# A change to a kernel

A Trainium2 kernel in Tile for eight cores. Each change is traced through the code before it is run; then its result is given, and at the end why.

## The inputs

From the reference program:

~~~python
kernel_name = 'mk_flamingo_gated_d1_seqx_r4_231fa4'
~~~

The reference program's inputs, by name, type and shape, before any split over the cores:

~~~text
x: bfloat16 [8, 512, 256]
ctx_1024: bfloat16 [8, 512, 256]
g_xattn: bfloat16 [1]
g_ffn: bfloat16 [1]
L0_xattn_Wq: bfloat16 [256, 256]
L0_xattn_Wkv: bfloat16 [256, 512]
L0_xattn_Wout: bfloat16 [256, 256]
L0_xattn_bout: bfloat16 [256]
L0_ffn_w_red: bfloat16 [256, 16]
L0_ffn_wg: bfloat16 [8, 16]
L0_ffn_w1: bfloat16 [8, 256, 1024]
L0_ffn_b1: bfloat16 [8, 1024]
L0_ffn_w2: bfloat16 [8, 1024, 256]
L0_ffn_b2: bfloat16 [8, 256]
~~~

## The kernel

This version passes the check below. Parts that the changes do not touch are left out, as marked.

~~~python
import concourse.bass as bass
import concourse.tile as tile
from concourse import mybir
import concourse.bass_isa as bisa
from concourse.kernels.custom_comms.mesh import tile_mesh_allgather_device
F32 = mybir.dt.float32
BF = mybir.dt.bfloat16
F16 = mybir.dt.float16
I32 = mybir.dt.int32
ALU = mybir.AluOpType
ACTF = mybir.ActivationFunctionType
AX = mybir.AxisListType
ENG = mybir.EngineType
SAFE = 75.0
def input_shard_spec():
    b = (("core_a", "core_b", "hbm"), None, None)
    return {"x": b, "ctx_1024": b}
def kernel(tc, ins, outs):
    nc = tc.nc
    V, S, G, T = nc.vector, nc.scalar, nc.gpsimd, nc.tensor
    x_d = ins["x"].rearrange("o (j p) d -> p (o j) d", p=128)
    c_d = ins["ctx_1024"].rearrange("o (j p) d -> p (o j) d", p=128)
    from contextlib import ExitStack
    with ExitStack() as st:
        man = st.enter_context(ExitStack())
        man.enter_context(tc.manual_schedule(engines={ENG.PE, ENG.Activation, ENG.DVE, ENG.Pool}))
        cst = st.enter_context(tc.tile_pool(name="cst", bufs=1))
        wk = st.enter_context(tc.tile_pool(name="wk", bufs=1))
        psx = st.enter_context(ExitStack())
        ps = psx.enter_context(tc.tile_pool(name="ps", bufs=2, space=bass.MemoryType.PSUM))
        def big(name, dt=F32, shape=(128, 2, 512)):
            return ps.tile(list(shape), dt, name=name, tag="big", bufs=2)
        def one(name, dt=F32, shape=(128, 512)):
            return ps.tile(list(shape), dt, name=name, tag="one", bufs=3)
        x_sb = cst.tile([128, 4, 256], BF, name="x_sb")
        c_sb = cst.tile([128, 4, 256], BF, name="c_sb")
        wkv = cst.tile([128, 2, 512], BF, name="wkv")
        wq = cst.tile([128, 2, 256], BF, name="wq")
        wo = cst.tile([128, 2, 256], BF, name="wo")
        wred = cst.tile([128, 2, 16], BF, name="wred")
        wg = cst.tile([8, 16], BF, name="wg")
        b1 = cst.tile([128, 1024], BF, name="b1")
        b2 = cst.tile([128, 256], BF, name="b2")
        bo = cst.tile([128, 256], BF, name="bo")
        gx = cst.tile([128, 2], BF, name="gx")
        w1 = cst.tile([128, 8, 2, 1024], BF, name="w1")
        w2 = cst.tile([128, 8, 8, 256], BF, name="w2")
# ... lines 48 to 51 left out
        zz = wk.tile([128, 512], BF, name="zz")
        V.memset(zz[:], 0.0)
        idb = cst.tile([128, 128], BF, name="idb")
        V.memset(idb[:], 1.0)
        G.affine_select(out=idb[:], in_=idb[:], pattern=[[-1, 128]], compare_op=ALU.is_equal, fill=0.0, base=0, channel_multiplier=1)
        mhalf = cst.tile([128, 4], F32, name="mhalf")
        V.memset(mhalf[:], -0.5)
        warm = wk.tile([128, 1], F32, name="warm")
        S.activation(warm[:], mhalf[:, 0:1], ACTF.Exp)
        hme = cst.tile([128, 8, 128], BF, name="hme")
        V.memset(hme[:], 1.0)
        G.affine_select(out=hme[:], in_=hme[:], pattern=[[-16, 8], [0, 128]], compare_op=ALU.is_ge, fill=0.0, base=0, channel_multiplier=1)
        G.affine_select(out=hme[:], in_=hme[:], pattern=[[16, 8], [0, 128]], compare_op=ALU.is_ge, fill=0.0, base=15, channel_multiplier=-1)
        vaug = cst.tile([128, 8, 16, 17], BF, name="vaug")
        V.memset(vaug[:, :, :, 16:17], 1.0)
        cT = cst.tile([128, 2, 512], BF, name="cT")
        xT = cst.tile([128, 2, 512], BF, name="xT")
        xn = cst.tile([128, 4, 256], BF, name="xn")
        kT = cst.tile([128, 2, 1024], BF, name="kT")
        qT = cst.tile([128, 2, 512], BF, name="qT")
        QE = cst.tile([128, 2, 8, 512], BF, name="QE", tag="r16")
        mv4 = wk.tile([128, 4, 2], F32, name="mv4")
        st4 = wk.tile([128, 4, 6], F32, name="st4")
        rs4 = wk.tile([128, 4], F32, name="rs4")
        def ln1_stats(a, b):
            for j in range(a, b):
                V.bn_stats(out=st4[:, j], in_=x_sb[:, j])
            for j in range(a, b):
                V.bn_aggr(out=mv4[:, j], in_=st4[:, j])
            V.tensor_scalar(out=rs4[:, a:b], in0=mv4[:, a:b, 1], scalar1=1e-5, scalar2=None, op0=ALU.add)
            G.tensor_tensor(out=rs4[:, a:b], in0=rs4[:, a:b], in1=mhalf[:, a:b], op=ALU.pow)
        def ln1_norm(a, b):
            for j in range(a, b):
                V.tensor_scalar(out=xn[:, j], in0=x_sb[:, j], scalar1=mv4[:, j, 0:1], scalar2=rs4[:, j:j + 1], op0=ALU.subtract, op1=ALU.mult)
        def ln1_T(a, b):
            n = 128 * (b - a)
            p = one("ptx", BF, (128, 2, n))
            for j in range(a, b):
                for k in range(2):
                    T.transpose(p[:, k, 128 * (j - a):128 * (j - a) + 128], xn[:, j, 128 * k:128 * k + 128], idb[:])
            V.tensor_copy(xT[:, :, 128 * a:128 * b], p[:])
        def proj(dst, w, col, src, eng):
            n = src.shape[-1]
            p = one("pp")
            for k in range(2):
                T.matmul(p[:, 0:n], lhsT=w[:, k, col:col + 128], rhs=src[:, k], start=k == 0, stop=k == 1)
            if eng is S:
                S.copy(dst, p[:, 0:n])
            else:
                V.tensor_copy(dst, p[:, 0:n])
        def vproj(src, base, j0, m):
            p = one("pv")
            for jj in range(m):
                for k in range(2):
                    T.matmul(p[:, 256 * jj:256 * jj + 256], lhsT=src[:, k, 128 * (j0 + jj):128 * (j0 + jj) + 128], rhs=wkv[:, k, 256:512],
                             start=jj == 0 and k == 0, stop=k == 1, skip_group_check=True)
            V.tensor_copy(vaug[:, base:base + m, :, 0:16], p[:, 0:256 * m].rearrange("p (a h d) -> p a h d", a=m, h=16))
        def expand(a, b):
            for hf in range(2):
                for t in range(a, b):
                    V.tensor_tensor(
                        out=QE[:, hf, :, 128 * t:128 * t + 128],
                        in0=qT[:, hf, 128 * t:128 * t + 128].unsqueeze(1).to_broadcast([128, 8, 128]),
                        in1=hme[:],
                        op=ALU.mult,
                    )
        pf = big("pf")
        for i in range(6):
            T.matmul(pf[:, 0], lhsT=zz[:, 0:128], rhs=zz[:], start=True, stop=True)
        pt = big("pt", BF, (128, 2, 512))
        for j in range(4):
            for k in range(2):
                T.transpose(pt[:, k, 128 * j:128 * j + 128], c_sb[:, j, 128 * k:128 * k + 128], idb[:])
        for k in range(2):
            S.copy(cT[:, k], pt[:, k])
# ... lines 127 to 129 left out
        ln1_stats(1, 4)
        proj(kT[:, 0, 0:512], wkv, 0, cT, S)
        for hf in range(2):
            proj(qT[:, hf, 0:128], wq, 128 * hf, xT[:, :, 0:128], V)
        proj(kT[:, 1, 0:512], wkv, 128, cT, S)
        expand(0, 1)
        ln1_norm(1, 4)
        def prologue_rest():
            vproj(cT, 0, 0, 2)
            yield
            ln1_T(1, 4)
            vproj(cT, 2, 2, 2)
            yield
            for hf in range(2):
                proj(kT[:, hf, 512:640], wkv, 256 * 0 + 128 * hf, xT[:, :, 0:128], V)
            vproj(xT, 4, 0, 1)
            yield
            for hf in range(2):
                proj(qT[:, hf, 128:512], wq, 128 * hf, xT[:, :, 128:512], V)
                yield
            expand(1, 2)
            for hf in range(2):
                proj(kT[:, hf, 640:1024], wkv, 128 * hf, xT[:, :, 128:512], V)
                yield
            vproj(xT, 5, 1, 1)
            yield
            vproj(xT, 6, 2, 2)
            yield
            expand(2, 3)
            yield
            expand(3, 4)
        G.memset(b1[:], 0.0)
        G.memset(b2[:], 0.0)
        nc.sync.dma_start(out=wred[:], in_=ins["L0_ffn_w_red"][:, :].rearrange("(k p) f -> p k f", p=128))
        nc.sync.dma_start(out=wg[:], in_=ins["L0_ffn_wg"][:, :])
        nc.sync.dma_start(out=gx[:, 0:1], in_=ins["g_xattn"][:].partition_broadcast(128))
        nc.sync.dma_start(out=gx[:, 1:2], in_=ins["g_ffn"][:].partition_broadcast(128))
        nc.sync.dma_start(out=bo[:], in_=ins["L0_xattn_bout"][:].partition_broadcast(128))
        nc.sync.dma_start(out=wo[:], in_=ins["L0_xattn_Wout"][:, :].rearrange("(k p) f -> p k f", p=128))
        nc.sync.dma_start(out=b1[0:8, :], in_=ins["L0_ffn_b1"][:, :])
        nc.sync.dma_start(out=b2[0:8, :], in_=ins["L0_ffn_b2"][:, :])
        for e in range(8):
            nc.sync.dma_start(out=w1[:, e], in_=ins["L0_ffn_w1"][e].rearrange("(k p) f -> p k f", p=128))
            nc.sync.dma_start(out=w2[:, e], in_=ins["L0_ffn_w2"][e].rearrange("(k p) f -> p k f", p=128))
        idf = cst.tile([128, 128], F32, name="idf")
        idh = cst.tile([128, 128], F16, name="idh")
        G.memset(idf[:], 1.0)
        G.affine_select(out=idf[:], in_=idf[:], pattern=[[-1, 128]], compare_op=ALU.is_equal, fill=0.0, base=0, channel_multiplier=1)
        V.tensor_copy(idh[:], idb[:])
        ones = cst.tile([128, 128], BF, name="ones")
        G.memset(ones[:], 1.0)
        ut = cst.tile([128, 128], BF, name="ut")
        G.affine_select(out=ut[:], in_=ones[:], pattern=[[1, 128]], compare_op=ALU.is_gt, fill=0.0, base=0, channel_multiplier=-1)
        iota = cst.tile([128, 384], F16, name="iota")
        G.iota(iota[:], pattern=[[1, 384]], base=0, channel_multiplier=0, allow_small_or_imprecise_dtypes=True)
        pid4 = cst.tile([128, 4], F32, name="pid4")
        G.iota(pid4[:], pattern=[[128, 4]], base=0, channel_multiplier=1, allow_small_or_imprecise_dtypes=True)
        io8 = cst.tile([128, 8], F32, name="io8")
        G.iota(io8[:], pattern=[[1, 8]], base=0, channel_multiplier=0, allow_small_or_imprecise_dtypes=True)
        ec = cst.tile([128, 8], F32, name="ec")
        G.memset(ec[:], 2.718281828459045)
        attn_slow = cst.tile([128, 4, 256], BF, name="attn_slow")
        G.memset(attn_slow[:], 0.0)
        sqq = wk.tile([128, 2, 512], BF, name="sqq")
        sqk = wk.tile([128, 2, 1024], BF, name="sqk")
        flag_box = []
        def bound():
            for hf in range(2):
                V.tensor_tensor(out=sqk[:, hf], in0=kT[:, hf], in1=kT[:, hf], op=ALU.mult)
                V.tensor_tensor(out=sqq[:, hf], in0=qT[:, hf], in1=qT[:, hf], op=ALU.mult)
                yield
            yield
            pn = one("pn")
            n = 0
            for hf in range(2):
                for src, m in ((sqq, 4), (sqk, 8)):
                    for j in range(m):
                        c = (hf * 4 + j) * 8 if src is sqq else 64 + (hf * 8 + j) * 8
                        T.matmul(pn[:, c:c + 8], lhsT=src[:, hf, 128 * j:128 * j + 128], rhs=hme[:, :, 0], start=n == 0, stop=True, skip_group_check=True)
                        n += 1
            mx2 = wk.tile([128, 2], F32, name="mx2")
            V.reduce_max(out=mx2[:, 0:1], in_=pn[:, 0:64], axis=AX.X)
            V.reduce_max(out=mx2[:, 1:2], in_=pn[:, 64:192], axis=AX.X)
            yield
            pm = one("pm")
            for i in range(2):
                T.transpose(pm[0:1, 128 * i:128 * i + 128], mx2[:, i:i + 1], idf[:])
            mxa = wk.tile([1, 2], F32, name="mxa")
            V.reduce_max(out=mxa[:], in_=pm[0:1, 0:256].rearrange("p (a b) -> p a b", a=2), axis=AX.X)
            fl = wk.tile([1, 1], F32, name="fl")
            V.tensor_tensor(out=fl[:], in0=mxa[:, 0:1], in1=mxa[:, 1:2], op=ALU.mult)
            flb = wk.tile([128, 1], BF, name="flb")
            V.memset(flb[:], 0.0)
            V.tensor_scalar(out=flb[0:1, :], in0=fl[:], scalar1=(SAFE * 4.0) ** 2, scalar2=None, op0=ALU.is_gt)
            yield
            yield
            pf = one("pf")
            T.matmul(pf[:, 0:1], lhsT=ones[:], rhs=flb[:], start=True, stop=True)
            flag = wk.tile([128, 1], I32, name="flag")
            V.tensor_copy(flag[:], pf[:, 0:1])
            yield
            flag_box.append(flag)
        tg = wk.tile([128, 2], F32, name="tg")
        S.activation(tg[:], gx[:], ACTF.Tanh)
        xb = cst.tile([128, 4, 256], F32, name="xb")
        gc = cst.tile([128, 2, 9], F32, name="gc")
        gcs = cst.tile([128, 2, 2, 9], BF, name="gcs")
        wgo = cst.tile([128, 2, 2, 9], BF, name="wgo")
        base9 = cst.tile([128, 4, 9], F32, name="base9")
        def gating_weights():
            for j in range(4):
                V.scalar_tensor_tensor(out=xb[:, j], in0=bo[:], scalar=tg[:, 0:1], in1=x_sb[:, j], op0=ALU.mult, op1=ALU.add)
            pc = one("pc")
            for k in range(2):
                T.matmul(pc[:, 0:16], lhsT=ones[:], rhs=wred[:, k, :], start=k == 0, stop=k == 1)
            yield
            csum = wk.tile([128, 16], F32, name="csum")
            V.tensor_scalar(out=csum[:], in0=pc[:, 0:16], scalar1=1.0 / 256, scalar2=None, op0=ALU.mult)
            wrc = wk.tile([128, 2, 16], F32, name="wrc")
            for k in range(2):
                V.tensor_tensor(out=wrc[:, k], in0=wred[:, k], in1=csum[:], op=ALU.subtract)
            wgf = wk.tile([8, 16], F32, name="wgf")
            wsq = wk.tile([8, 16], F32, name="wsq")
            wss = wk.tile([8, 1], F32, name="wss")
            half8 = wk.tile([8, 1], F32, name="half8")
# ... lines 255 to 270 left out
            wgT = wk.tile([16, 384], F32, name="wgT")
# ... lines 272 to 286 left out
            woT = wk.tile([128, 2, 256], BF, name="woT")
            V.tensor_copy(woT[:], pwo[:])
            yield
            yield
            def times_gc(p, lhs):
                n = 0
                for k in range(2):
                    for w in range(2):
                        T.matmul(p, lhsT=lhs[:, k], rhs=gcs[:, w, k], start=n == 0, stop=n == 3)
                        n += 1
# ... lines 297 to 303 left out
            wgo_f = wk.tile([128, 2, 9], F32, name="wgo_f")
# ... lines 305 to 307 left out
            bb9 = wk.tile([128, 9], F32, name="bb9")
            for j in range(5):
# ... lines 310 to 313 left out
                xf = wk.tile([128, 2, 128], BF, name="xf", tag="xf", bufs=2)
# ... lines 315 to 318 left out
                if j == 0:
                    V.tensor_scalar(out=bb9[:], in0=pl[:, 0:9], scalar1=tg[:, 0:1], scalar2=None, op0=ALU.mult)
                else:
                    V.tensor_tensor(out=base9[:, j - 1], in0=pl[:, 0:9], in1=bb9[:], op=ALU.add)
                yield
        x1 = cst.tile([128, 4, 256], F32, name="x1")
        xn2 = cst.tile([128, 4, 256], BF, name="xn2")
        ol = cst.tile([128, 4, 16], BF, name="ol")
        sc = cst.tile([128, 4], F32, name="sc")
        ohT = cst.tile([128, 512], BF, name="ohT")
        G.memset(ohT[:], 0.0)
        mis = ps.tile([128, 6, 8], F32, name="mis", tag="mis", bufs=1)
        XA = cst.tile([128, 2, 768], BF, name="XA")
        G.memset(XA[:, :, 384:768], 0.0)
        XB = cst.tile([128, 2, 256], BF, name="XB")
        G.memset(XB[:, :, 128:256], 0.0)
        XR = cst.tile([128, 8, 2, 512], BF, name="XR")
        why = "counts and prefix counts of the 512 local tokens, made by this program"
        def load_regs(src, engines, lo, hi):
            _, v = nc.values_load_multi_w_load_instructions(src, engines=engines, min_val=lo, max_val=hi, skip_runtime_bounds_check_because=why)
            return v
        pos = cst.tile([128, 4], F32, name="pos")
        def slots(p_, j, dst):
            junk = wk.tile([128, 8], F32, name="junk", tag="junk", bufs=2)
            V.scalar_tensor_tensor(out=junk[:], in0=p_, scalar=1.0, in1=ol[:, j, 0:8], op0=ALU.mult, op1=ALU.mult, accum_out=dst)
        def post_a(qt, po):
            rc = wk.tile([128, 16, 1], F32, name="rc", tag="rc", bufs=2)
            V.reciprocal(out=rc[:], in_=po[:, :, 16:17])
            at = wk.tile([128, 256], BF, name="at", tag="at", bufs=2)
            V.tensor_tensor(out=at[:].rearrange("p (h d) -> p h d", h=16), in0=po[:, :, 0:16], in1=rc[:].to_broadcast([128, 16, 16]), op=ALU.mult)
            return at
        def post_b(qt, at, box):
# ... lines 351 to 355 left out
            aT = wk.tile([128, 2, 128], BF, name="aT", tag="aT", bufs=2)
# ... lines 357 to 360 left out
            for k in range(2):
                for w in range(2):
                    T.matmul(pl[:, 0:9], lhsT=aT[:, k, :], rhs=wgo[:, w, k], start=n == 0, stop=n == 3)
                    n += 1
            pw2 = one("pw2")
            for k in range(2):
                T.matmul(pw2[:, 0:256], lhsT=aT[:, k, :], rhs=wo[:, k, :], start=k == 0, stop=k == 1)
            lg = wk.tile([128, 9], F32, name="lg", tag="lg", bufs=2)
            V.tensor_tensor(out=lg[:], in0=pl[:, 0:9], in1=base9[:, qt], op=ALU.add)
            m8 = wk.tile([128, 8], F32, name="m8", tag="m8", bufs=2)
            V.max(out=m8[:], in_=lg[:, 0:8])
            V.scalar_tensor_tensor(out=x1[:, qt], in0=pw2[:, 0:256], scalar=tg[:, 0:1], in1=xb[:, qt], op0=ALU.mult, op1=ALU.add)
            ix = wk.tile([128, 8], mybir.dt.uint32, name="ix", tag="ix", bufs=2)
            V.max_index(out=ix[:], in_max=m8[:], in_values=lg[:, 0:8])
            st6 = wk.tile([128, 6], F32, name="st6", tag="st6", bufs=2)
            V.bn_stats(out=st6[:], in_=x1[:, qt])
            ixf = wk.tile([128, 1], F32, name="ixf", tag="ixf", bufs=2)
            V.tensor_copy(ixf[:], ix[:, 0:1])
            mv = wk.tile([128, 2], F32, name="mv", tag="mv", bufs=2)
            V.bn_aggr(out=mv[:], in_=st6[:])
            V.tensor_scalar(out=ol[:, qt, 0:8], in0=io8[:], scalar1=ixf[:], scalar2=None, op0=ALU.is_equal)
            V.tensor_scalar(out=ol[:, qt, 8:16], in0=io8[:], scalar1=ixf[:], scalar2=None, op0=ALU.is_gt)
            rs = wk.tile([128, 1], F32, name="rs", tag="rs", bufs=2)
            V.tensor_scalar(out=rs[:], in0=mv[:, 1:2], scalar1=1e-5, scalar2=None, op0=ALU.add)
# ... lines 385 to 388 left out
            if qt == 3:
# ... lines 390 to 393 left out
                pos3 = wk.tile([128, 1], F32, name="pos3")
                slots(prt[:, 0], 3, pos3[:])
            T.matmul(mis[:, 4:6].rearrange("p a e -> p (a e)"), lhsT=ones[:], rhs=ol[:, qt], start=first, stop=qt == 3, skip_group_check=True)
            if qt == 3:
                cnt = wk.tile([1, 24], I32, name="cnt")
# ... lines 399 to 402 left out
            if qt == 2:
# ... lines 404 to 410 left out
                cA = wk.tile([1, 16], I32, name="cA")
                V.tensor_copy(cA[:], mis[0:1, 4:6].rearrange("p a e -> p (a e)"))
                posA = wk.tile([128, 3], F32, name="posA")
                permA = cst.tile([128, 3, 384], BF, name="permA")
# ... lines 415 to 431 left out
            if qt == 3:
                permB = wk.tile([128, 128], BF, name="permB")
                V.tensor_scalar(out=permB[:], in0=iota[:, 0:128], scalar1=pos3[:], scalar2=None, op0=ALU.is_equal)
                p = one("pgatB", F32, (128, 2, 128))
                for k in range(2):
                    T.matmul(p[:, k], lhsT=xn2[:, 3, 128 * k:128 * k + 128], rhs=permB[:], start=k == 0, stop=True, skip_group_check=True)
                S.copy(XB[:, :, 0:128], p[:])
                box["cnt"] = cnt
                yield
            yield
            ld = wk.tile([128, 8], F32, name="ld", tag="ld", bufs=2)
            V.tensor_scalar(out=ld[:], in0=lg[:, 0:8], scalar1=m8[:, 0:1], scalar2=rs[:], op0=ALU.subtract, op1=ALU.mult)
            es = wk.tile([128, 8], F32, name="es", tag="es", bufs=2)
            G.tensor_tensor(out=es[:], in0=ec[:], in1=ld[:], op=ALU.pow)
            ss = wk.tile([128, 1], F32, name="ss", tag="ss", bufs=2)
            yield
            yield
            V.reduce_sum(out=ss[:], in_=es[:], axis=AX.X)
            V.reciprocal(out=ss[:], in_=ss[:])
            V.tensor_tensor(out=sc[:, qt:qt + 1], in0=ss[:], in1=tg[:, 1:2], op=ALU.mult)
            yield
            for j in range(4):
                T.matmul(mis[:, j], lhsT=ones[:], rhs=ol[:, qt, 8:16], start=False, stop=False, skip_group_check=True)
                if j > qt:
                    T.matmul(mis[:, j], lhsT=ones[:], rhs=ol[:, qt, 0:8], start=False, stop=False, skip_group_check=True)
            T.matmul(mis[:, qt], lhsT=ut[:], rhs=ol[:, qt, 0:8], start=False, stop=True, skip_group_check=True)
            pot = one("pot", BF, (8, 128))
            T.transpose(pot[:], ol[:, qt, 0:8], idb[:])
            V.tensor_copy(ohT[0:8, 128 * qt:128 * qt + 128], pot[:])
        units = []
        for qt in range(4):
            kts = [0, 1, 2, 4, 3] if qt == 0 else [0, 4 + qt, 1, 2, 3] + [4 + i for i in range(qt)]
            for kt in kts:
                for hf in range(2):
                    units.append((qt, kt, hf, kt == kts[0] and hf == 0, kt == kts[-1] and hf == 1))
        prs, pos_ps, ats, box = {}, {}, {}, {}
        tasks = [prologue_rest()]
        LAG = 3
        def step(n):
            for g in tasks[:n]:
                if next(g, tasks) is tasks:
                    tasks.remove(g)
        for u in range(len(units) + LAG):
            if u < len(units):
                qt, kt, hf, first, last = units[u]
                sp = big("sp", F32, (128, 8, 128))
                for q4 in range(2):
                    T.matmul(sp[:, 4 * q4:4 * q4 + 4, :], lhsT=kT[:, hf, 128 * kt:128 * kt + 128],
                             rhs=QE[:, hf, 4 * q4:4 * q4 + 4, 128 * qt:128 * qt + 128], start=True, stop=True)
                pr = prs[u] = wk.tile([128, 8, 128], BF, name="pr", tag="pr", bufs=5)
                S.activation(pr[:], sp[:], ACTF.Exp, scale=0.25)
                if kt == 4 + qt:
                    G.affine_select(out=pr[:], in_=pr[:], pattern=[[0, 8], [1, 128]], compare_op=ALU.is_ge, fill=0.0, base=0, channel_multiplier=-1)
# ... lines 485 to 487 left out
            if v >= 0:
                qt, kt, hf, first, last = units[v]
                if first:
                    pos_ps[qt] = one("po", F32, (128, 16, 17))
                po = pos_ps[qt]
                pr = prs.pop(v)
                for h in range(8):
                    T.matmul(po[:, 8 * hf + h, :], lhsT=pr[:, h, :], rhs=vaug[:, kt, 8 * hf + h, :], start=first and h == 0,
                             stop=last, skip_group_check=True)
                if last:
                    ats[qt] = post_a(qt, po)
                    if qt > 0:
                        tasks.append(post_b(qt, ats[qt], box))
            if u == 5:
                tasks.append(gating_weights())
            if u == 11:
                tasks.append(bound())
            if u == 20:
                while flag_box == []:
                    step(2)
                flreg = nc.values_load(flag_box[0][0:1, 0:1], min_val=0, max_val=1)
                slow_path(tc, flreg, QE, kT, vaug, attn_slow, idb, wk, one)
                tasks.append(post_b(0, ats[0], box))
            step(2)
        while tasks and "cnt" not in box:
            step(1)
        cnt, offB = box["cnt"], box["offB"]
        stB = load_regs(cnt[0:1, 8:16], (ENG.DVE,), 0, 128)
        cn = load_regs(cnt[0:1, 0:8], (ENG.PE, ENG.Activation, ENG.DVE), 1, 512)
        tr = [T.shape_register(e) for e in range(8)]
        tb = [T.shape_register(8 + e) for e in range(8)]
        ar = [S.shape_register(e) for e in range(8)]
        vr = [V.shape_register(e) for e in range(8)]
        for e in range(8):
            V.tensor_copy(XR[:, e, :, bass.ds(offB[e], 128)], XB[:, :, bass.ds(stB[e], 128)])
        for h4 in range(0, 8, 4):
            T.move_shape(tr[h4:h4 + 4], [[(1, cn[e])] for e in range(h4, h4 + 4)])
            T.move_shape(tb[h4:h4 + 4], [[(0, cn[e])] for e in range(h4, h4 + 4)])
            V.move_shape(vr[h4:h4 + 4], [[(1, cn[e])] for e in range(h4, h4 + 4)])
            S.move_shape(ar[h4:h4 + 4], [[(1, cn[e]), (512, 2)] for e in range(h4, h4 + 4)])
        starts = load_regs(cnt[0:1, 16:24], (ENG.DVE,), 0, 512)
        YRs = [cst.tile([128, 2, 512], BF, name=f"YR{i}") for i in range(2)]
        for t in YRs:
            G.memset(t[:], 0.0)
        YT = cst.tile([128, 2, 1024], BF, name="YT")
        hTs, yps = {}, {}
        def up(e, f2):
            if f2 == 0:
                hTs[e] = wk.tile([128, 8, 512], BF, name="hT", tag="hT", bufs=2)
            hp = big("hp")
            for ff in range(2):
                ft = 2 * f2 + ff
                o = hp[:, ff, :].shape_from_register(tr[e])
                T.matmul(o, lhsT=b1[:, 128 * ft:128 * ft + 128], rhs=idb[:, e:e + 1].to_broadcast([128, 512]).shape_from_register(tb[e]), start=True, stop=False)
                for k in range(2):
                    T.matmul(o, lhsT=w1[:, e, k, 128 * ft:128 * ft + 128],
                             rhs=XR[:, e, k].shape_from_register(tr[e]), start=False, stop=k == 1)
            S.activation(hTs[e][:, 2 * f2:2 * f2 + 2, :].shape_from_register(ar[e]), hp[:].shape_from_register(ar[e]), ACTF.Gelu)
        def down(e, f2):
            d = f2 // 2
            if f2 % 2 == 0:
                yps[e, d] = one("yp")
            yp = yps[e, d]
            o = yp[:].shape_from_register(tr[e])
            for ft in range(4 * (f2 % 2), 4 * (f2 % 2) + 4):
                T.matmul(o, lhsT=w2[:, e, ft, 128 * d:128 * d + 128], rhs=hTs[e][:, ft, :].shape_from_register(tr[e]), start=ft == 0, stop=ft == 7)
            if f2 % 2:
                V.tensor_copy(YRs[e % 2][:, d].shape_from_register(vr[e]), yp[:].shape_from_register(vr[e]))
            if f2 == 3:
                V.tensor_copy(YT[:, :, bass.ds(starts[e], 512)], YRs[e % 2][:])
        permT = cst.tile([128, 4, 512], BF, name="permT")
        def way_back():
            posh = wk.tile([128, 4], F16, name="posh")
            for j in range(4):
                slots(mis[:, j], j, pos[:, j:j + 1])
            V.tensor_copy(posh[:], pos[:])
            yield
            pb = one("pb")
            for j in range(4):
                T.matmul(pb[:, 128 * j:128 * j + 128], lhsT=posh[:, j:j + 1].to_broadcast([128, 128]), rhs=idh[:], start=j == 0, stop=True, skip_group_check=True)
            yield
            pbs = wk.tile([128, 512], F16, name="pbs")
            V.tensor_copy(pbs[:], pb[:])
            for s in range(4):
                V.tensor_scalar(out=permT[:, s], in0=pbs[:], scalar1=pid4[:, s:s + 1], scalar2=None, op0=ALU.is_equal)
                yield
            for j in range(4):
# ... lines 575 to 589 left out
        Y = cst.tile([128, 4, 256], BF, name="Y")
        for s in range(4):
# ... lines 592 to 594 left out
            if s % 2:
                S.copy(Y[:, s].rearrange("p (a b) -> p a b", a=2), p[:])
            else:
                V.tensor_copy(Y[:, s].rearrange("p (a b) -> p a b", a=2), p[:])
        ob = cst.tile([128, 4, 256], BF, name="ob")
        for j in range(4):
            p = one("pz")
            for s in range(4):
                T.matmul(p[:, 0:256], lhsT=permT[:, s, 128 * j:128 * j + 128], rhs=Y[:, s], start=s == 0, stop=s == 3)
            V.scalar_tensor_tensor(out=ob[:, j], in0=p[:, 0:256], scalar=sc[:, j:j + 1], in1=x1[:, j], op0=ALU.mult, op1=ALU.add)
        man.close()
        every = cst.tile([128, 8, 1024], BF, name="every", tag="r16")
        tile_mesh_allgather_device(tc, every[:], ob[:].rearrange("p j d -> p (j d)"), "R p f -> S p R f", replica_groups=[list(range(8))])
        nc.sync.dma_start(out=outs[0].rearrange("r (j p) d -> p r j d", p=128), in_=every[:].rearrange("p r (j d) -> p r j d", j=4))
def slow_path(tc, flreg, QE, kT, vaug, attn_slow, idb, wk, one):
    nc = tc.nc
    V, S, G, T = nc.vector, nc.scalar, nc.gpsimd, nc.tensor
    q_flat = QE[:].rearrange("p a h t -> p (a h t)")
    o_flat = attn_slow[:].rearrange("p q d -> p (q d)")
    with tc.If(flreg, preferred_fallthrough_block=False):
        s = wk.tile([128, 2048], F32, name="slow_s", tag="hT", bufs=2)
        w = wk.tile([128, 4096], BF, name="slow_w", tag="hT", bufs=2)
        small = wk.tile([128, 4], F32, name="slow_m")
        mask, p, pT = w[:, 0:896], w[:, 1024:2048], w[:, 2048:3072]
        G.memset(mask, 0.0)
        G.affine_select(out=mask, in_=mask, pattern=[[-1, 896]], compare_op=ALU.is_ge, fill=-1e30, base=384, channel_multiplier=1)
        sp = one("slow_sp")
        pt = one("slow_pt", BF, (128, 1024))
        for hf in range(2):
            with tc.For_i(0, 8) as hh:
                with tc.For_i(0, 4) as qt:
                    for half in range(2):
                        T.matmul(sp[:], lhsT=q_flat[:, bass.ds(hf * 4096 + hh * 512 + qt * 128, 128)],
                                 rhs=kT[:, hf, 512 * half:512 * half + 512], start=True, stop=True)
                        if half == 0:
                            V.tensor_scalar(out=s[:, 0:512], in0=sp[:], scalar1=0.25, scalar2=None, op0=ALU.mult)
                        else:
                            V.scalar_tensor_tensor(out=s[:, 512:1024], in0=sp[:], scalar=0.25, in1=w[:, bass.ds(384 - qt * 128, 512)], op0=ALU.mult, op1=ALU.add)
                    V.reduce_max(out=small[:, 0:1], in_=s[:, 0:1024], axis=AX.X)
                    V.tensor_scalar(out=small[:, 1:2], in0=small[:, 0:1], scalar1=-1.0, scalar2=None, op0=ALU.mult)
                    S.activation(p, s[:, 0:1024], ACTF.Exp, bias=small[:, 1:2], accum_out=small[:, 2:3])
                    V.reciprocal(out=small[:, 3:4], in_=small[:, 2:3])
                    for kt in range(8):
                        T.transpose(pt[:, 128 * kt:128 * kt + 128], w[:, 1024 + 128 * kt:1152 + 128 * kt], idb[:])
                    V.tensor_copy(pT, pt[:])
                    for kt in range(8):
                        T.matmul(sp[:, 0:16], lhsT=w[:, 2048 + 128 * kt:2176 + 128 * kt],
                                 rhs=vaug[:, kt].rearrange("p h d -> p (h d)")[:, bass.ds(hf * 136 + hh * 17, 16)], start=kt == 0, stop=kt == 7)
                    V.tensor_scalar(out=o_flat[:, bass.ds(hf * 128 + hh * 16 + qt * 256, 16)], in0=sp[:, 0:16], scalar1=small[:, 3:4], scalar2=None, op0=ALU.mult)
~~~

## The check

Each version is built for the chip and then run in the instruction-level simulator with its race detector on. The run must end, and the outputs must be finite and agree with the reference within bounds. A version can fail by a data race, a semaphore race, a deadlock, NaN or inf, wrong values, a read of memory that it has not written, or a refusal by the build. The simulator fills memory that was never written with NaN and refuses most reads of bytes that still belong to an earlier tile. Tile gives a tile its slot at its first write; tiles of one tag take their slots in the order in which the code first writes them, while other ready work may be reordered; a deadlock over slots is found when the kernel is built.

## Change 1, to the kernel above

~~~diff
--- before.py
+++ after.py
@@ -1,8 +1,8 @@
 import concourse.bass as bass
 import concourse.tile as tile
 from concourse import mybir
-import concourse.bass_isa as bisa
-from concourse.kernels.custom_comms.mesh import tile_mesh_allgather_device
+from concourse.libnrt import PhysicalAddress
+from concourse.replica_groups import get_dma_mask_from_physical, logical_to_physical_core_id
 F32 = mybir.dt.float32
 BF = mybir.dt.bfloat16
 F16 = mybir.dt.float16
@@ -11,13 +11,37 @@
 ACTF = mybir.ActivationFunctionType
 AX = mybir.AxisListType
 ENG = mybir.EngineType
+GROUP = [list(range(8))]
 SAFE = 75.0
+class Meter:
+    def __init__(self, engine, cost):
+        self.engine, self.cost, self.t = engine, cost, 0.0
+    def __getattr__(self, name):
+        call = getattr(self.engine, name)
+        if name in ("shape_register", "move_shape"):
+            return call
+        def metered(*a, **k):
+            self.t += self.cost(a, k)
+            return call(*a, **k)
+        return metered
+def free_size(ap):
+    if not hasattr(ap, "shape"):
+        return 64
+    n = 1
+    for d in ap.shape[1:]:
+        n *= d
+    return n
+def dve_us(a, k):
+    out = k.get("out", a[0] if a else None)
+    return (100 + 0.7 * max(free_size(x) for x in [out, k.get("in_", out), k.get("in0", out)])) / 960
+def pe_us(a, k):
+    return max(0.025, free_size(k.get("rhs", a[0] if a else None)) / 1950 + 0.003)
 def input_shard_spec():
     b = (("core_a", "core_b", "hbm"), None, None)
     return {"x": b, "ctx_1024": b}
 def kernel(tc, ins, outs):
     nc = tc.nc
-    V, S, G, T = nc.vector, nc.scalar, nc.gpsimd, nc.tensor
+    V, S, G, T = Meter(nc.vector, dve_us), nc.scalar, nc.gpsimd, Meter(nc.tensor, pe_us)
     x_d = ins["x"].rearrange("o (j p) d -> p (o j) d", p=128)
     c_d = ins["ctx_1024"].rearrange("o (j p) d -> p (o j) d", p=128)
     from contextlib import ExitStack
@@ -64,12 +88,14 @@
         G.affine_select(out=hme[:], in_=hme[:], pattern=[[16, 8], [0, 128]], compare_op=ALU.is_ge, fill=0.0, base=15, channel_multiplier=-1)
         vaug = cst.tile([128, 8, 16, 17], BF, name="vaug")
         V.memset(vaug[:, :, :, 16:17], 1.0)
+        every = cst.tile([128, 4, 8, 256], BF, name="every")
+        cc = st.enter_context(tc.collective(replica_groups=GROUP, shared_outs=[every[:]], sems=4))
         cT = cst.tile([128, 2, 512], BF, name="cT")
         xT = cst.tile([128, 2, 512], BF, name="xT")
         xn = cst.tile([128, 4, 256], BF, name="xn")
         kT = cst.tile([128, 2, 1024], BF, name="kT")
         qT = cst.tile([128, 2, 512], BF, name="qT")
-        QE = cst.tile([128, 2, 8, 512], BF, name="QE", tag="r16")
+        QE = {}
         mv4 = wk.tile([128, 4, 2], F32, name="mv4")
         st4 = wk.tile([128, 4, 6], F32, name="st4")
         rs4 = wk.tile([128, 4], F32, name="rs4")
@@ -106,15 +132,16 @@
                     T.matmul(p[:, 256 * jj:256 * jj + 256], lhsT=src[:, k, 128 * (j0 + jj):128 * (j0 + jj) + 128], rhs=wkv[:, k, 256:512],
                              start=jj == 0 and k == 0, stop=k == 1, skip_group_check=True)
             V.tensor_copy(vaug[:, base:base + m, :, 0:16], p[:, 0:256 * m].rearrange("p (a h d) -> p a h d", a=m, h=16))
-        def expand(a, b):
+        def expand(t):
+            QE[t] = cst.tile([128, 2, 8, 128], BF, name="QE", tag="QE", bufs=2)
             for hf in range(2):
-                for t in range(a, b):
-                    V.tensor_tensor(
-                        out=QE[:, hf, :, 128 * t:128 * t + 128],
-                        in0=qT[:, hf, 128 * t:128 * t + 128].unsqueeze(1).to_broadcast([128, 8, 128]),
-                        in1=hme[:],
-                        op=ALU.mult,
-                    )
+                V.tensor_tensor(
+                    out=QE[t][:, hf],
+                    in0=qT[:, hf, 128 * t:128 * t + 128].unsqueeze(1).to_broadcast([128, 8, 128]),
+                    in1=hme[:],
+                    op=ALU.mult,
+                )
+                yield
         pf = big("pf")
         for i in range(6):
             T.matmul(pf[:, 0], lhsT=zz[:, 0:128], rhs=zz[:], start=True, stop=True)
@@ -132,8 +159,10 @@
         for hf in range(2):
             proj(qT[:, hf, 0:128], wq, 128 * hf, xT[:, :, 0:128], V)
         proj(kT[:, 1, 0:512], wkv, 128, cT, S)
-        expand(0, 1)
+        for _ in expand(0):
+            pass
         ln1_norm(1, 4)
+        self0 = []
         def prologue_rest():
             vproj(cT, 0, 0, 2)
             yield
@@ -143,21 +172,18 @@
             for hf in range(2):
                 proj(kT[:, hf, 512:640], wkv, 256 * 0 + 128 * hf, xT[:, :, 0:128], V)
             vproj(xT, 4, 0, 1)
+            self0.append(1)
             yield
             for hf in range(2):
                 proj(qT[:, hf, 128:512], wq, 128 * hf, xT[:, :, 128:512], V)
                 yield
-            expand(1, 2)
+            yield from expand(1)
             for hf in range(2):
                 proj(kT[:, hf, 640:1024], wkv, 128 * hf, xT[:, :, 128:512], V)
                 yield
             vproj(xT, 5, 1, 1)
             yield
             vproj(xT, 6, 2, 2)
-            yield
-            expand(2, 3)
-            yield
-            expand(3, 4)
         G.memset(b1[:], 0.0)
         G.memset(b2[:], 0.0)
         nc.sync.dma_start(out=wred[:], in_=ins["L0_ffn_w_red"][:, :].rearrange("(k p) f -> p k f", p=128))
@@ -190,10 +216,11 @@
         G.memset(ec[:], 2.718281828459045)
         attn_slow = cst.tile([128, 4, 256], BF, name="attn_slow")
         G.memset(attn_slow[:], 0.0)
-        sqq = wk.tile([128, 2, 512], BF, name="sqq")
-        sqk = wk.tile([128, 2, 1024], BF, name="sqk")
         flag_box = []
         def bound():
+            sq = wk.tile([128, 4096], BF, name="sq", tag="hT", bufs=2)
+            sqq = sq[:, 0:1024].rearrange("p (h t) -> p h t", h=2)
+            sqk = sq[:, 1024:3072].rearrange("p (h t) -> p h t", h=2)
             for hf in range(2):
                 V.tensor_tensor(out=sqk[:, hf], in0=kT[:, hf], in1=kT[:, hf], op=ALU.mult)
                 V.tensor_tensor(out=sqq[:, hf], in0=qT[:, hf], in1=qT[:, hf], op=ALU.mult)
@@ -231,14 +258,14 @@
             flag_box.append(flag)
         tg = wk.tile([128, 2], F32, name="tg")
         S.activation(tg[:], gx[:], ACTF.Tanh)
-        xb = cst.tile([128, 4, 256], F32, name="xb")
+        x1 = cst.tile([128, 4, 256], F32, name="x1")
         gc = cst.tile([128, 2, 9], F32, name="gc")
         gcs = cst.tile([128, 2, 2, 9], BF, name="gcs")
         wgo = cst.tile([128, 2, 2, 9], BF, name="wgo")
         base9 = cst.tile([128, 4, 9], F32, name="base9")
         def gating_weights():
             for j in range(4):
-                V.scalar_tensor_tensor(out=xb[:, j], in0=bo[:], scalar=tg[:, 0:1], in1=x_sb[:, j], op0=ALU.mult, op1=ALU.add)
+                V.scalar_tensor_tensor(out=x1[:, j], in0=bo[:], scalar=tg[:, 0:1], in1=x_sb[:, j], op0=ALU.mult, op1=ALU.add)
             pc = one("pc")
             for k in range(2):
                 T.matmul(pc[:, 0:16], lhsT=ones[:], rhs=wred[:, k, :], start=k == 0, stop=k == 1)
@@ -321,7 +348,6 @@
                 else:
                     V.tensor_tensor(out=base9[:, j - 1], in0=pl[:, 0:9], in1=bb9[:], op=ALU.add)
                 yield
-        x1 = cst.tile([128, 4, 256], F32, name="x1")
         xn2 = cst.tile([128, 4, 256], BF, name="xn2")
         ol = cst.tile([128, 4, 16], BF, name="ol")
         sc = cst.tile([128, 4], F32, name="sc")
@@ -332,6 +358,9 @@
         G.memset(XA[:, :, 384:768], 0.0)
         XB = cst.tile([128, 2, 256], BF, name="XB")
         G.memset(XB[:, :, 128:256], 0.0)
+        YRs = [cst.tile([128, 2, 512], BF, name=f"YR{i}") for i in range(2)]
+        for t in YRs:
+            G.memset(t[:], 0.0)
         XR = cst.tile([128, 8, 2, 512], BF, name="XR")
         why = "counts and prefix counts of the 512 local tokens, made by this program"
         def load_regs(src, engines, lo, hi):
@@ -369,7 +398,7 @@
             V.tensor_tensor(out=lg[:], in0=pl[:, 0:9], in1=base9[:, qt], op=ALU.add)
             m8 = wk.tile([128, 8], F32, name="m8", tag="m8", bufs=2)
             V.max(out=m8[:], in_=lg[:, 0:8])
-            V.scalar_tensor_tensor(out=x1[:, qt], in0=pw2[:, 0:256], scalar=tg[:, 0:1], in1=xb[:, qt], op0=ALU.mult, op1=ALU.add)
+            V.scalar_tensor_tensor(out=x1[:, qt], in0=pw2[:, 0:256], scalar=tg[:, 0:1], in1=x1[:, qt], op0=ALU.mult, op1=ALU.add)
             ix = wk.tile([128, 8], mybir.dt.uint32, name="ix", tag="ix", bufs=2)
             V.max_index(out=ix[:], in_max=m8[:], in_values=lg[:, 0:8])
             st6 = wk.tile([128, 6], F32, name="st6", tag="st6", bufs=2)
@@ -444,8 +473,8 @@
             es = wk.tile([128, 8], F32, name="es", tag="es", bufs=2)
             G.tensor_tensor(out=es[:], in0=ec[:], in1=ld[:], op=ALU.pow)
             ss = wk.tile([128, 1], F32, name="ss", tag="ss", bufs=2)
-            yield
-            yield
+            for _ in range(6 if qt == 3 else 2):
+                yield
             V.reduce_sum(out=ss[:], in_=es[:], axis=AX.X)
             V.reciprocal(out=ss[:], in_=ss[:])
             V.tensor_tensor(out=sc[:, qt:qt + 1], in0=ss[:], in1=tg[:, 1:2], op=ALU.mult)
@@ -460,24 +489,43 @@
             V.tensor_copy(ohT[0:8, 128 * qt:128 * qt + 128], pot[:])
         units = []
         for qt in range(4):
-            kts = [0, 1, 2, 4, 3] if qt == 0 else [0, 4 + qt, 1, 2, 3] + [4 + i for i in range(qt)]
+            kts = [0, 1, 2, 3, 4] if qt == 0 else [0, 4 + qt, 1, 2, 3] + [4 + i for i in range(qt)]
             for kt in kts:
                 for hf in range(2):
                     units.append((qt, kt, hf, kt == kts[0] and hf == 0, kt == kts[-1] and hf == 1))
-        prs, pos_ps, ats, box = {}, {}, {}, {}
-        tasks = [prologue_rest()]
+        prs, pos_ps, ats, box, exps = {}, {}, {}, {}, {}
+        pro = prologue_rest()
+        tasks = [pro]
         LAG = 3
         def step(n):
             for g in tasks[:n]:
                 if next(g, tasks) is tasks:
                     tasks.remove(g)
+        def finish_task(g):
+            while g in tasks:
+                if next(g, tasks) is tasks:
+                    tasks.remove(g)
+        late = {"V": 0.0, "T": 0.0}
+        def paced():
+            late["V"] = max(0.0, late["V"] - 0.9)
+            late["T"] = max(0.0, late["T"] - 0.18)
+            for g in list(tasks):
+                if late["V"] > 0.4 or late["T"] > 0.25:
+                    break
+                v0, t0 = V.t, T.t
+                if next(g, tasks) is tasks:
+                    tasks.remove(g)
+                late["V"] += V.t - v0
+                late["T"] += T.t - t0
         for u in range(len(units) + LAG):
             if u < len(units):
                 qt, kt, hf, first, last = units[u]
+                if first and qt >= 2:
+                    finish_task(exps[qt])
                 sp = big("sp", F32, (128, 8, 128))
                 for q4 in range(2):
                     T.matmul(sp[:, 4 * q4:4 * q4 + 4, :], lhsT=kT[:, hf, 128 * kt:128 * kt + 128],
-                             rhs=QE[:, hf, 4 * q4:4 * q4 + 4, 128 * qt:128 * qt + 128], start=True, stop=True)
+                             rhs=QE[qt][:, hf, 4 * q4:4 * q4 + 4], start=True, stop=True)
                 pr = prs[u] = wk.tile([128, 8, 128], BF, name="pr", tag="pr", bufs=5)
                 S.activation(pr[:], sp[:], ACTF.Exp, scale=0.25)
                 if kt == 4 + qt:
@@ -496,19 +544,33 @@
                              stop=last, skip_group_check=True)
                 if last:
                     ats[qt] = post_a(qt, po)
-                    if qt > 0:
+                    if qt > 1:
+                        while qt == 3 and tasks:
+                            step(1)
                         tasks.append(post_b(qt, ats[qt], box))
-            if u == 5:
-                tasks.append(gating_weights())
-            if u == 11:
-                tasks.append(bound())
-            if u == 20:
-                while flag_box == []:
-                    step(2)
+            if u == 4:
+                gat = gating_weights()
+                tasks.append(gat)
+            if u == 10:
+                exps[2] = expand(2)
+                tasks.append(exps[2])
+                bnd = bound()
+                tasks.append(bnd)
+            if u == 25:
+                finish_task(gat)
+                finish_task(bnd)
                 flreg = nc.values_load(flag_box[0][0:1, 0:1], min_val=0, max_val=1)
-                slow_path(tc, flreg, QE, kT, vaug, attn_slow, idb, wk, one)
+                slow_path(tc, flreg, qT, hme, kT, vaug, attn_slow, idb, wk, one)
+                exps[3] = expand(3)
+                tasks.append(exps[3])
                 tasks.append(post_b(0, ats[0], box))
-            step(2)
+                tasks.append(post_b(1, ats[1], box))
+            paced()
+            if u == 7:
+                while self0 == []:
+                    step(1)
+            if u == 9:
+                finish_task(pro)
         while tasks and "cnt" not in box:
             step(1)
         cnt, offB = box["cnt"], box["offB"]
@@ -526,9 +588,6 @@
             V.move_shape(vr[h4:h4 + 4], [[(1, cn[e])] for e in range(h4, h4 + 4)])
             S.move_shape(ar[h4:h4 + 4], [[(1, cn[e]), (512, 2)] for e in range(h4, h4 + 4)])
         starts = load_regs(cnt[0:1, 16:24], (ENG.DVE,), 0, 512)
-        YRs = [cst.tile([128, 2, 512], BF, name=f"YR{i}") for i in range(2)]
-        for t in YRs:
-            G.memset(t[:], 0.0)
         YT = cst.tile([128, 2, 1024], BF, name="YT")
         hTs, yps = {}, {}
         def up(e, f2):
@@ -562,6 +621,8 @@
                 slots(mis[:, j], j, pos[:, j:j + 1])
             V.tensor_copy(posh[:], pos[:])
             yield
+            yield
+            yield
             pb = one("pb")
             for j in range(4):
                 T.matmul(pb[:, 128 * j:128 * j + 128], lhsT=posh[:, j:j + 1].to_broadcast([128, 128]), rhs=idh[:], start=j == 0, stop=True, skip_group_check=True)
@@ -603,13 +664,26 @@
                 T.matmul(p[:, 0:256], lhsT=permT[:, s, 128 * j:128 * j + 128], rhs=Y[:, s], start=s == 0, stop=s == 3)
             V.scalar_tensor_tensor(out=ob[:, j], in0=p[:, 0:256], scalar=sc[:, j:j + 1], in1=x1[:, j], op0=ALU.mult, op1=ALU.add)
         man.close()
-        every = cst.tile([128, 8, 1024], BF, name="every", tag="r16")
-        tile_mesh_allgather_device(tc, every[:], ob[:].rearrange("p j d -> p (j d)"), "R p f -> S p R f", replica_groups=[list(range(8))])
-        nc.sync.dma_start(out=outs[0].rearrange("r (j p) d -> p r j d", p=128), in_=every[:].rearrange("p r (j d) -> p r j d", j=4))
-def slow_path(tc, flreg, QE, kT, vaug, attn_slow, idb, wk, one):
+        out_v = outs[0].rearrange("r (j p) d -> p j r d", p=128)
+        for arm in tc.SwitchCoreId([ENG.Pool, ENG.SP], n=256):
+            rank = arm.logical % 8
+            chip = arm.logical - rank
+            phys = [logical_to_physical_core_id(chip + i, arm.node_id_4) for i in range(8)]
+            masks = [get_dma_mask_from_physical(phys[i], phys[0]) for i in range(8)]
+            if rank:
+                dst = PhysicalAddress.from_phys(phys[0], node_id=arm.node_id_4)
+                for j in range(4):
+                    cc.remote_dma(every[:, j, rank], ob[:, j], remote_sem=cc.sems[j], pid=dst.pnc, routing_id=dst.rid, dma_engine_mask=masks[rank])
+            else:
+                cc.wait_entry_barrier(synchronizes=[every[:]])
+                for j in range(4):
+                    nc.sync.dma_start(out=out_v[:, j, 0], in_=ob[:, j])
+                for j in range(4):
+                    cc.wait_inc(cc.sems[j], sum(m.bit_count() for m in masks[1:]), acquire=[every[:]])
+                    nc.sync.dma_start(out=out_v[:, j, 1:8], in_=every[:, j, 1:8])
+def slow_path(tc, flreg, qT, hme, kT, vaug, attn_slow, idb, wk, one):
     nc = tc.nc
     V, S, G, T = nc.vector, nc.scalar, nc.gpsimd, nc.tensor
-    q_flat = QE[:].rearrange("p a h t -> p (a h t)")
     o_flat = attn_slow[:].rearrange("p q d -> p (q d)")
     with tc.If(flreg, preferred_fallthrough_block=False):
         s = wk.tile([128, 2048], F32, name="slow_s", tag="hT", bufs=2)
@@ -623,8 +697,10 @@
         for hf in range(2):
             with tc.For_i(0, 8) as hh:
                 with tc.For_i(0, 4) as qt:
+                    V.tensor_tensor(out=w[:, 3072:3200], in0=qT[:, hf, bass.ds(qt * 128, 128)],
+                                    in1=hme[:].rearrange("p h t -> p (h t)")[:, bass.ds(hh * 128, 128)], op=ALU.mult)
                     for half in range(2):
-                        T.matmul(sp[:], lhsT=q_flat[:, bass.ds(hf * 4096 + hh * 512 + qt * 128, 128)],
+                        T.matmul(sp[:], lhsT=w[:, 3072:3200],
                                  rhs=kT[:, hf, 512 * half:512 * half + 512], start=True, stop=True)
                         if half == 0:
                             V.tensor_scalar(out=s[:, 0:512], in0=sp[:], scalar1=0.25, scalar2=None, op0=ALU.mult)
~~~

### Trace

1. The hunks in order, without judgement.
 - Imports: `bisa` and `tile_mesh_allgather_device` go; `PhysicalAddress`, the mask helper and the core-id helper come.
 - `Meter`, `free_size`, `dve_us`, `pe_us`: V and T become wrappers that add up estimated time.
 - `every` moves to the front as [128,4,8,256] BF; `cc` opens with 4 semaphores.
 - `QE` becomes a dict of [128,2,8,128] tiles, tag "QE", bufs=2; `expand(t)` becomes a generator.
 - `prologue_rest` sets `self0` and expands only t=1.
 - `sqq`, `sqk` become views of `sq`, tag "hT".
 - `xb` is folded into `x1`.
 - `YRs` and its memsets move up.
 - `post_b` yields 6 times for qt 3; `way_back` gains two yields.
 - Unit order for qt 0 is [0,1,2,3,4]; `paced`, `finish_task` and new trigger points replace `step(2)`.
 - The output: ranks 1..7 send to rank 0, which alone writes `outs[0]`.
 - `slow_path` builds its masked q in `w[:, 3072:3200]`.

2. Meter. `metered` forwards all arguments and returns the result. `proj` tests `eng is S`; S is not wrapped, so the test still separates the cases. `V.memset(zz[:], 0.0)` takes `a[0]`, `T.transpose(p, ...)` takes `a[0]`, matmuls take `rhs`. `move_shape` and `shape_register` bypass the cost. For `XR[:, e, k].shape_from_register(tr[e])` the cost reads `.shape`; whether that entry is a plain number is not settled by the printed lines. The emitted instruction is unchanged in every case.

3. Which units exist? qt 0 has 5 key tiles, so u=0..9; qt 1 has 6, u=10..21; qt 2 has 7, u=22..35; qt 3 has 8, u=36..51. LAG is 3, so the last v is 51 at u=54.

4. Does `paced` write vaug and kT before the units read them? At u=0 both lates are 0, so the prologue writes vaug 0,1: T late is 4*(256/1950+0.003)=0.537, V late (100+358)/960=0.48. At u=1 T late is 0.357, above 0.25, so it stops. At u=2 it is 0.177 and the step does `ln1_T(1, 4)` and vaug 2,3; T late becomes about 1.13. From u=3 to u=6 it falls to 0.41; at u=7 it is 0.23, and the step writes kT 512:640 and vaug 4, then `self0.append(1)`. Reads: vaug 0 at u=3, vaug 2 at u=7 (v=4), kT 512:640 at u=8, vaug 4 at u=11. All follow their writes. Even if the figures drifted, `while self0 == []: step(1)` at u=7 forces kT and vaug 4.

5. The rest of the prologue is forced by `if u == 9: finish_task(pro)`: qT 128:512, QE[1], kT 640:1024, vaug 5..7. QE[1] is first read at u=10.

6. QE slots. QE[0] and QE[1] fill the two slots. QE[2] is appended at u=10, after all ten qt 0 readers are emitted, so its first write waits on matmuls already ahead of it on PE. `finish_task(exps[2])` at u=22 completes it. QE[3] is created at u=25; QE[1]'s last reader is u=21, and the slow path no longer reads QE. `finish_task(exps[3])` runs at u=36. No cycle arises, because each wait points to earlier program text.

7. `sq` and the "hT" tag. `sq` is 8 KiB, the tag's size. sqq covers 0:1024, sqk 1024:3072; both are written in full before the pn matmuls. The first trip reads columns 0..127 of sqq[:,0], the last 896..1023 of sqk[:,1]. `bound` joins at u=10, after the prologue ended, so kT and qT are complete. `finish_task(bnd)` at u=25 precedes `slow_path`, so both slots can free for `slow_s` and `slow_w`. `src is sqq` still holds, since the same AP objects go through the loop. pn's reads end before its yield, so bound holds no PSUM slot across one.

8. `slow_path`: the product is qT columns qt*128..+127 times hme columns hh*128..+127. For hf=0, hh=7, qt=3 it reads qT 384..511 and hme 896..1023, both in bounds. This equals the old QE block. Mask 0:896, p 1024:2048, pT 2048:3072 and the new 3072:3200 are disjoint inside 4096. The stationary operand is bf16 [128,128] in SBUF, which is legal.

9. `x1` in place of `xb`. `gating_weights` writes all four x1 rows; `finish_task(gat)` at u=25 precedes every `post_b`. The update reads and writes the same elements in one instruction, output index equal to input index, with pw2 as the only PSUM tensor input. The Trainium skill's page on PSUM allows one such input for VectorE. Some lines of the gating code and post_b are left out; no use of `xb` remains in the printed ones.

10. Order of `post_b` and `mis`. Tasks 0 and 1 join at u=25 in that order, 2 at u=38, 3 after `while qt == 3 and tasks: step(1)`. Each `paced` pass walks the list from its head, so task 1 never overtakes 0 and task 2 never overtakes 1. The count matmuls into `mis[:, 4:6]` therefore come in qt order before cA is read. Task 3's extra yields delay its `mis[:, j]` matmuls; `way_back` reads `mis[:, j]`. Where `way_back` is stepped is in the left-out part, so this stays an unconfirmed risk.

11. PSUM tag "one", three banks. Can lockstep of post_b 0 and 1 exhaust it? po holds one bank; pl and pw2 take two. A cycle would need the other post_b to hold a transpose tile over a yield. The lines around `aT` are left out, so nothing printed shows such a hold. Banks total 4+3+1=8, as before.

12. Space: QE falls from the shared 16 KiB to 8, `every` adds 16, xb saves 4, sqq and sqk save 6. Net is -2 KiB. No further sum is needed.

13. The gather. Rank r in 1..7 sends `ob[:, j]` into `every[:, j, r]` on core 0, raising `cc.sems[j]`. Rank 0 waits for `sum(m.bit_count() for m in masks[1:])`, the seven senders' engine counts, then reads `every[:, j, 1:8]`. Senders use `masks[rank]` from the same formula, so the targets match if each engine adds one, as the Trainium skill's DMA page describes for participating engines. One semaphore per j keeps the four waits apart, and the full count requires all seven. Slot 0 of `every` is never written and never read; rank 0's rows go straight from `ob`.

14. Does anything order a sender behind rank 0's readiness? Only rank 0 calls `wait_entry_barrier`; the senders print none. `every` is a whole allocation of its own with no earlier local access, so early data overwrites nothing. Whether `remote_dma` carries the entry wait for its semaphores is inside the `tc.collective` builder; the Trainium skill does not say. This is the main possible semaphore race.

15. Ranks 1..7 leave `outs[0]` unwritten. Rank 0 writes index 0 and 1:8 for all four j, the full output. Whether the check reads only that copy is not printed.

16. `YRs` memsets on Pool precede all partial writes in `down`, so the 512-wide copy still reads written bytes.

17. Weighing: no certain fault follows from a printed line. The riskiest new access is rank 0's read of `every[:, j, 1:8]`, closed by `cc.wait_inc(..., acquire=[every[:]])` with the full count. The remaining doubts are the senders' missing explicit barrier, the single written output and the hidden stepping. The forecast is a pass, with moderate confidence.

Verdict before the run: it passes the check (chance of passing: 64 in 100).

### Result

The version passed the check.

## Why change 1 passed

A near version read memory that it had not written, or went out of bounds:

~~~text
concourse.bass_interp.WorkerFailure: Worker process crashed during simulation: 1 (exit code 1), 2 (exit code 1), 3 (exit code 1), 4 (exit code 1), 5 (exit code 1), 6 (exit code 1), 7 (exit code 1), 8 (exit code 1)
Worker 1 raised RuntimeError: Attempt to read data for sbuf tensor kT_144 (id: 29) accessed memory that's uninitialized
(The other workers' errors are in this exception's `raised`, and on stderr.)
~~~

From that version to this one:

~~~diff
--- before.py
+++ after.py
@@ -490,5 +490,5 @@
         units = []
         for qt in range(4):
-            kts = [0, 1, 2, 4, 3] if qt == 0 else [0, 4 + qt, 1, 2, 3] + [4 + i for i in range(qt)]
+            kts = [0, 1, 2, 3, 4] if qt == 0 else [0, 4 + qt, 1, 2, 3] + [4 + i for i in range(qt)]
             for kt in kts:
                 for hf in range(2):
~~~

The place most likely to break is the read of `kT[:, hf, 512:640]` by the units of qt 0. `paced()` now decides when the prologue advances. The `Meter` costs give, after the pass at u=2, a T lateness of about 1.13. It falls by 0.18 a unit to 0.41 at u=6, above the limit of 0.25, and to 0.23 at u=7. Only then does the section that writes kT 512:640 run, and `while self0 == []: step(1)` at u=7 forces it in any case.

With `[0, 1, 2, 3, 4]`, kt=4 is u=8 and u=9, after that write in program order. In the near version `[0, 1, 2, 4, 3]` puts kt=4 at u=6 and u=7, so its matmul is written before the projection. The message reports such a read: tensor `kT_144` "accessed memory that's uninitialized". It names kT but not the columns; they can only be 512:640, since columns 0:512 are written before the loop and those from 640 on are first read after `finish_task(pro)` at u=9.

The original kernel had the near version's order and was protected by `step(2)`, which ran that section at the end of u=2.

The rule comes from the code and the message: Tile orders a read only after writes that the program has already issued.

The trace in hindsight. The forecast was right. Step 4 decided it: its lateness figures and the line `while self0 == []: step(1)` place the write at u=7 and the read at u=8, and a recount agrees. It did not spell out that the reordered `kts` is what makes u=7 early enough.



Steps 10 and 11 rested partly on left-out lines of `post_b` and `way_back`. For the build and the simulator, the result settles the doubts about the cost reading `.shape`, the stepping, the PSUM slots, the senders without a printed barrier and the output written by rank 0 alone.

To carry over. When a fixed number of generator steps per unit is replaced by cost pacing, list for each tile slice the unit that first reads it and the latest point where its write is forced. A reorder of the units must be checked against those forced points.
